# A change to a kernel

A Trainium2 kernel in raw Bass. Each change is traced through the code before it is run; then its result is given, and at the end why.

## The inputs

The reference program's inputs, by name, type and shape:

~~~text
L0_attn_x: float32 [8, 256, 256]
L0_attn_time_decay: float32 [256]
L0_attn_time_first: float32 [256]
L0_attn_time_mix_k: float32 [256]
L0_attn_time_mix_v: float32 [256]
L0_attn_time_mix_r: float32 [256]
L0_attn_Wk: float32 [256, 256]
L0_attn_Wv: float32 [256, 256]
L0_attn_Wr: float32 [256, 256]
L0_attn_Wo: float32 [256, 256]
L0_ffn_gate_w: float32 [8, 256]
L0_ffn_gate_proj: float32 [8, 176, 256]
L0_ffn_up_proj: float32 [8, 176, 256]
L0_ffn_down_proj: float32 [8, 256, 176]
L1_attn_q_w: float32 [256, 256]
L1_attn_q_b: float32 [256]
L1_attn_k_w: float32 [256, 256]
L1_attn_k_b: float32 [256]
L1_attn_v_w: float32 [256, 256]
L1_attn_v_b: float32 [256]
L1_attn_o_w: float32 [256, 256]
L1_attn_o_b: float32 [256]
L1_ffn_w1: float32 [704, 256]
L1_ffn_w2: float32 [704, 256]
L1_ffn_w3: float32 [256, 704]
~~~

## The kernel

This version passes the check below. Parts that the changes do not touch are left out, as marked.

~~~python
from contextlib import ExitStack
import concourse.bass as bass
from concourse import mybir
P = 128
F32 = mybir.dt.float32
F32R = mybir.dt.float32r
U32 = mybir.dt.uint32
I32 = mybir.dt.int32
ALU = mybir.AluOpType
ACT = mybir.ActivationFunctionType
AX_X = mybir.AxisListType.X
B, T, C = 8, 256, 256
KC = C // P
NT = T // P
E, F = 8, 176
FE = P // E
NCH = F // FE
HID = 704
NF = -(-HID // P)
# ... lines 20 to 31 left out
LOW = -1e38
MIX, U_COL, TD_COL, QB_COL = 0, 3, 4, 5
NVEC = 6
NTOK = B * T
NTILE = NTOK // P
TILES = 2 * NTOK // P + E - 1
REGION = NTOK + P
# ... lines 39 to 44 stand in the diff
EARLY = FIRST + NT * E - min(NT, MOST) - min(NT, FIRST - MOST)
HALF = 96
# ... lines 47 to 57 left out
def past(eng, sem, value):
    if value >= 1:
        eng.wait_ge(sem, value)
def build(nc, xT, x, vecs, rows, consts, mask, Wk, Wv, Wr, Wo, gate_w, w_gate, w_up, w_down,
          Wq3, Wk3, Wv3, Wo3, W1, W2, W3, out):
    ctx = ExitStack()
    with ctx:
        def sb(name, shape, dt=F32):
            return ctx.enter_context(nc.sbuf_tensor(name, shape, dt))
        def sem(name):
# ... lines 68 to 71 left out
        def halves(i):
            return bank[i][:, :].rearrange("p (k t) -> p k t", k=2)
        x1 = sb("x1", [P, NTILE, C])
        gu = sb("gu", [P, 2, KC, NCH * P])
        dn = sb("dn", [P, 2, E, C])
        kv_hi = sb("kv_hi", [P, KC, 2 * C], F32R)
        kv_lo = sb("kv_lo", [P, KC, 2 * C], F32R)
# ... lines 79 to 81 left out
        w1q = sb("w1q", [P, KC, NF * P], F32R)
        w2q = sb("w2q", [P, KC, (NF - 1) * P], F32R)
        w3q = sb("w3q", [P, NF, C], F32R)
        vec = sb("vec", [P, KC, NVEC])
# ... lines 86 to 88 left out
        before = sb("before", [P, P])
# ... lines 90 to 93 left out
        wdec = sb("wdec", [P, KC])
        unmix = sb("unmix", [P, KC, 3])
# ... lines 96 to 106 left out
        pair = sb("pair", [P, 2])
# ... lines 108 to 110 left out
        wsum = sb("wsum", [P, 3])
        thr = sb("thr", [P, 2, 3])
# ... lines 113 to 119 stand in the diff
        hot = sb("hot", [P, NTILE, 2, E])
        hots = sb("hots", [P, NT, E])
        seen = sb("seen", [P, 2, NT, E])
        hot_row = sb("hot_row", [P, NT, 2, E])
        pos_f = sb("pos_f", [P, NTILE, 2])
        rel = sb("rel", [P, 2 * NTILE])
# ... lines 126 to 133 left out
        pos = sb("pos", [P, NTILE, 2], U32)
# ... lines 135 to 150 left out
        rs = sb("rs", [P, 4, NT])
        nm = sb("nm", [P, 4, NT])
# ... lines 153 to 164 stand in the diff
            n = 1
            for d in shape:
                n *= d
            place[0] = start + n
            assert place[0] <= 12800, place[0]
            flat = arena[:, start:start + n]
            names = "abcd"[:len(shape)]
            if len(shape) == 1:
                return flat
            pat = f"p ({' '.join(names)}) -> p {' '.join(names)}"
# ... lines 175 to 182 stand in the diff
        kU = then(KC, T)
        kP = then(KC, T)
        mM = then(KC, T)
        eA = then(KC, T)
        eB = then(KC, T)
        eC = then(KC, T)
        gate = then(KC, T)
        bv = then(KC, T)
        num = then(KC, T)
        den = then(KC, T)
        nn = then(KC, T)
        dd = then(KC, T)
# ... lines 195 to 218 left out
        x3 = [then(NT, C) for _ in range(2)]
        x4 = [then(NT, C) for _ in range(2)]
        in_x, in_vec, in_small, in_gu, in_dn = map(
            sem, ("in_x", "in_vec", "in_small", "in_gu", "in_dn"))
        in_kvr = [sem(f"in_w{j}") for j in "kvr"]
        in_w12, in_w3, in_att, in_late, in_bias = map(
# ... lines 225 to 243 stand in the diff
        valid_at, where_at, taken_at = (1, 4), (2, 5), 3
        order_at, found_at, done_at = (1, 4), (2, 5), 3
        pairs_at = 4
        xt_in = [sem(f"xt{i}_in") for i in range(XT_DEPTH)]
        y_out = [sem(f"y{i}_out") for i in range(Y_DEPTH)]
        xtp_ok, xtT_ok, gu_ok, sg_ok, h_ok, hTp_ok, hT_ok, ym_ok, ysb_ok = map(
            sem, ("xtp_ok", "xtT_ok", "gu_ok", "sg_ok", "h_ok", "hTp_ok", "hT_ok", "ym_ok", "ysb_ok"))
        wsum_ok, gamma_ok, thr_ok, low_ok, quant_ok = map(
            sem, ("wsum_ok", "gamma_ok", "thr_ok", "low_ok", "quant_ok"))
        att_hi_ok, att_lo_ok, bias_hi_ok, bias_ok = map(sem, ("att_hi_ok", "att_lo_ok", "bias_hi_ok", "bias_ok"))
        got = [sem("got_even"), sem("got_odd")]
        mix0_ok, x2Tp_ok, x2h_ok, x2l_ok, kp_ok, vp_ok, qp_mm, nk_ok, ek_ok, kp1_ok, v_ok, ones8_ok = map(
            sem, ("mix0_ok", "x2Tp_ok", "x2h_ok", "x2l_ok", "kp_ok", "vp_ok", "qp_mm", "nk_ok", "ek_ok", "kp1_ok", "v_ok",
                  "ones8_ok"))
        qm_ok, eq_ok, qp_ok, kvs_ok, kvm_ok, at_ok, z_step, an_ok, anTp_ok, anT_ok, o3_ok = map(
            sem, ("qm_ok", "eq_ok", "qp_ok", "kvs_ok", "kvm_ok", "at_ok", "z_step", "an_ok", "anTp_ok",
                  "anT_ok", "o3_ok"))
        x3Tp_ok, x3h_ok, x3l_ok, f_mm, th_ok, fx_ok, fh_ok, fl_ok, w3_ok = map(
            sem, ("x3Tp_ok", "x3h_ok", "x3l_ok", "f_mm", "th_ok", "fx_ok", "fh_ok", "fl_ok", "w3_ok"))
        out_even, out_odd = sem("out_even"), sem("out_odd")
        r_ok = [sem(f"r{i}_ok") for i in range(4)]
        stat_step, dev_step = sem("stat_step"), sem("dev_step")
        mv_ok = [sem(f"mv{i}_ok") for i in range(4)]
        nm_ok = [sem(f"nm{i}_ok") for i in range(4)]
        x_ok = [sem(f"x{i}_ok") for i in range(4)]
# ... lines 269 to 274 left out
        def tiles_of(b):
            return slice(NT * b, NT * (b + 1))
        def chunk(d):
            return slice(d * P, (d + 1) * P)
        block = ctx.enter_context(nc.Block())
        @block.sync
        def _(sp):
            sp.dma_start(raw_kvr[:, 0, :, :], chunked(Wk)).then_inc(in_kvr[0], 16)
            sp.dma_start(xs[0][:, :, 1:], xT_v[0]).then_inc(in_xsb[0], 16)
            for j, w in ((1, Wv), (2, Wr)):
                sp.dma_start(raw_kvr[:, j, :, :], chunked(w)).then_inc(in_kvr[j], 16)
            sp.dma_start(xs[1][:, :, 1:], xT_v[1]).then_inc(in_xsb[1], 16)
# ... lines 287 to 289 left out
            for b in range(2):
                sp.dma_start(x1[:, tiles_of(b), :], x_v[b]).then_inc(in_x0, 16)
            sp.wait_ge(in_small, 48)
            for b in range(2, B):
                sp.dma_start(x1[:, tiles_of(b), :], x_v[b]).then_inc(in_x, 16)
            def later(b):
                if b < 4:
# ... lines 297 to 303 stand in the diff
                        sp.dma_start(dn[(c - 5) * FE:(c - 4) * FE, 1, :, :], dn_v[c]).then_inc(in_dn, 16)
                if b == 5:
                    for i, w in enumerate((W1, W2)):
                        sp.dma_start(raw12[:, i, :, :], chunked(w)).then_inc(in_w12, 16)
                if b == 6:
                    last = HID // P
                    sp.dma_start(raw3[:, 0:last, :], chunked(W3[0:last * P, :])).then_inc(in_w3, 16)
                    for p0 in (0, LEFT):
                        sp.dma_start(raw3[p0:p0 + LEFT, last, :], W3[last * P:HID, :]).then_inc(in_w3, 16)
# ... lines 313 to 319 stand in the diff
                return sp.value_load(table[0:1, T_BASE + i:T_BASE + i + 1], min_val=0, max_val=ROWS - P)
            def load(i):
# ... lines 322 to 328 stand in the diff
                load(i)
            sp.wait_ge(zero_ok, 1)
# ... lines 331 to 335 left out
            sp.wait_ge(scat2_ok, 16 * 2 * NT * (B - FULL_AT))
            sp.wait_ge(pad_ok, 16 * E)
            for i in range(FIRST, TILES):
                load(i)
                if i == FIRST + 3:
# ... lines 341 to 343 left out
                    for j in range(3):
                        sp.dma_start(bias_raw[:, j * C:(j + 1) * C],
                                     rows[j:j + 1, :].broadcast_to([P, C])).then_inc(in_bias, 16)
            for b in range(B):
                sp.wait_ge(x_ok[3], b + 1)
# ... lines 349 to 352 left out
        def _(pe):
# ... lines 354 to 357 left out
            def split(left, right):
                (lh, ll), (rh, rl) = left, right
                return (lh, rh), (lh, rl), (ll, rh)
            def transposes(src, dst):
                for t in range(NT):
                    for k in range(KC):
                        last = pe.transpose(dst[:, k, chunk(t)], src[:, t, chunk(k)], ident)
# ... lines 365 to 380 stand in the diff
                if b == 0:
                    pe.wait_ge(in_small, 48)
                past(pe, r_ok[0], b)
                for t in range(NT):
                    last = product(halves(4)[:, t, :], [(nn[:, k, chunk(t)], wo1[:, k, :]) for k in range(KC)])
                last.then_inc(o1_ok, 1)
            def turn_x1(b):
                if b == 0:
                    pe.wait_ge(in_small, 48)
                pe.wait_ge(x_ok[0], b + 1)
                past(pe, x1T_ok, b)
                transposes(x1[:, tiles_of(b), :], halves(5)).then_inc(x1Tp_ok, 1)
            def logits(b):
# ... lines 394 to 397 left out
                if b == B - 1:
                    pe.wait_ge(row_ok, b)
# ... lines 400 to 405 left out
            def rank(b):
                pe.wait_ge(seen1_ok, b + 1)
                if b == 0:
                    pe.wait_ge(cleared, 1)
                    pe.wait_ge(before_ok, 1)
# ... lines 411 to 421 left out
                last.then_inc(rank_ok, 1)
# ... lines 423 to 433 left out
            def a_slot(s):
                old, now, new = s - 2, s - 1, s + 1
# ... lines 436 to 442 stand in the diff
                    logits(old)
                if 0 <= now < B - 1:
                    output(now)
                if 0 <= new < B:
                    past(pe, cv_ok, new - 1)
                    project(new, 1, halves(1 + new % 2), vp_mm)
# ... lines 449 to 452 left out
                if 0 <= new < B:
                    past(pe, gate_ok, new)
                    project(new, 2, halves(3), rp_mm)
            pe.wait_ge(cleared, 1)
            for i in range(WARM):
                pe.matmul(bank[7][:, 0:P], ones[:, :], ones[:, :], start=True, stop=True)
            for s in range(-1, B - 1):
# ... lines 460 to 466 stand in the diff
                for k in range(KC):
                    last = pe.transpose(bank[BANK_XT][:, chunk(k)], xt[:, i % XT_DEPTH, chunk(k)], ident)
# ... lines 469 to 475 left out
            def gate_up(i, e):
                pe.wait_ge(xtT_ok, i + 1)
                past(pe, h_ok, i - 1)
                if i == 0:
                    pe.wait_ge(in_gu, 32)
                    pe.wait_ge(cv_ok, B - 1)
                if i == 1:
                    pe.wait_ge(gate_ok, B)
# ... lines 484 to 488 left out
            def turn_hidden(i):
                pe.wait_ge(h_ok, i + 1)
                past(pe, hT_ok, i)
                if i == 0:
                    pe.wait_ge(row_ok, FULL_AT + 1)
                for q, c0 in enumerate((0, F - HALF)):
                    last = pe.transpose(bank[BANK_HT][0:HALF, chunk(q)], h[:, i % 2, c0:c0 + HALF], ident)
                last.then_inc(hTp_ok, 1)
            def down(i, e):
                pe.wait_ge(hT_ok, i + 1)
# ... lines 499 to 505 stand in the diff
                                     start=q == 0, stop=q == 1)
                last.then_inc(ym_ok, 1)
# ... lines 508 to 713 left out
        def _(act):
            def copy(dst, src):
                return act.activation(dst, src, ACT.Copy)
            def normalise(i, src, dst, value):
                act.wait_ge(nm_ok[i], value)
                for t in range(NT):
                    last = act.activation(dst[:, t, :], src[:, t, :], ACT.Identity, bias=nm[:, i, t:t + 1],
                                          scale=rs[:, i, t:t + 1])
# ... lines 722 to 740 stand in the diff
                last.then_inc(ku_ok, 1)
            def copy_x1T(b):
                act.wait_ge(x1Tp_ok, b + 1)
                past(act, lg_ok, b)
                copy(x1T[:, :, :], halves(5)).then_inc(x1T_ok, 1)
            def exponentials(s):
                act.wait_ge(barg_ok, s + 1)
                act.activation(eB[:, :, 0:T - 1], eB[:, :, 0:T - 1], ACT.Exp).then_inc(bexp_ok, 1)
                act.wait_ge(aarg_ok, s + 1)
                if s == 0:
                    act.wait_ge(wdec_ok, 1)
                for k in range(KC):
                    last = act.activation(eA[:, k, 0:T - 1], eA[:, k, 0:T - 1], ACT.Exp, bias=wdec[:, k:k + 1])
                last.then_inc(aexp_ok, 1)
# ... lines 755 to 771 stand in the diff
                if 0 <= old:
                    copy_x1T(old)
# ... lines 774 to 785 stand in the diff
            def turned(i):
                act.wait_ge(xtp_ok, i + 1)
                past(act, gu_ok, i - 1)
                copy(xtT[:, i % 2, :], bank[BANK_XT][:, 0:C]).then_inc(xtT_ok, 1)
# ... lines 790 to 793 left out
            def evacuate(i):
                act.wait_ge(ym_ok, i + 1)
                past(act, y_out[i % Y_DEPTH], 16 * (i // Y_DEPTH))
                copy(ysb[:, i % Y_DEPTH, :], bank[BANK_Y][:, 0:C]).then_inc(ysb_ok, 1)
# ... lines 798 to 807 left out
            def prepare(i):
# ... lines 809 to 811 left out
                if i == 5:
                    copy(kv_hi[:, 1, :], raw_kv[:, 1, :]).then_inc(att_hi_ok, 1)
                if i == 6:
                    copy(q_hi[:, :, :], raw_q[:, :, :]).then_inc(att_hi_ok, 1)
                if i == 7:
                    act.wait_ge(in_bias, 48)
                    copy(bias_hi[:, :], bias_raw[:, :])
# ... lines 819 to 826 stand in the diff
            normalise_x1(B - 2)
            turned(2)
            copy_x1T(B - 2)
            act.preload_act_table_set("silu_and_others")
# ... lines 831 to 841 left out
            def x2_high(b):
                act.wait_ge(x2Tp_ok, b + 1)
                past(act, qp_mm, b)
                copy(xT_hi[:, :, :], halves(4)).then_inc(x2h_ok, 1)
# ... lines 846 to 853 left out
            def tanh_half(b, p):
# ... lines 855 to 861 left out
                act.activation(dst, gate_in, ACT.Tanh, scale=0.5).then_inc(th_ok, 1)
# ... lines 863 to 890 left out
            def c_slot(s):
# ... lines 892 to 899 left out
                if attn:
                    act.wait_ge(qm_ok, s + 1)
                    act.activation(eq[:, :, :], eq[:, :, :], ACT.Exp).then_inc(eq_ok, 1)
# ... lines 903 to 928 left out
        def _(dve):
            stats_done = [0]
            def statistics(i, dst, value):
# ... lines 932 to 939 left out
                    last = dve.bn_aggr(mv[:, i, t, :], st[:, i, t, :])
# ... lines 941 to 953 stand in the diff
            dve.wait_ge(in_vec, 16)
            dve.tensor_scalar(unmix[:, :, :], vec[:, :, MIX:MIX + 3], -1.0, 1.0, ALU.mult, ALU.add).then_inc(unmix_ok, 1)
            dve.tensor_scalar(qb1[:, :], vec[:, :, QB_COL], 1.0, None, ALU.add)
# ... lines 957 to 979 stand in the diff
                dve.tensor_tensor(eC[:, :, :], kU[:, :, :], mM[:, :, :], ALU.subtract).then_inc(carg_ok, 1)
            def finish_y(b):
                dve.wait_ge(inv_ok, b + 1)
                dve.wait_ge(z_ok, b + 1)
                dve.tensor_tensor(nn[:, :, :], nn[:, :, :], dd[:, :, :], ALU.mult).then_inc(y_ok, 1)
            def states(s):
                v = halves(1 + s % 2)
                dve.wait_ge(bexp_ok, s + 1)
# ... lines 988 to 1000 stand in the diff
                past(dve, o1_ok, s)
# ... lines 1002 to 1034 stand in the diff
                dve.wait_ge(route_step, 4 * b + 3)
                if b == 0:
                    dve.wait_ge(consts_f, 2)
                past(dve, seen_ok, b)
                dve.tensor_tensor(seen[:, b % 2, 1, :], seen[:, b % 2, 0, :], hots[:, 0, :], ALU.add).then_inc(seen1_ok, 1)
                dve.wait_ge(seen1_ok, b + 1)
                dve.tensor_tensor(seen[:, (b + 1) % 2, 0, :], seen[:, b % 2, 1, :], hots[:, 1, :],
                                  ALU.add).then_inc(seen_ok, 1)
            def positions(b):
                dve.wait_ge(rank_ok, b + 1)
                ranks = bank[7][:, 0:NT * E] if b <= FULL_AT else bank[6][:, 2 * E:2 * E + NT * E]
                dve.tensor_tensor(hot_row[:, :, :, :], hot[:, tiles_of(b), :, :],
                                  ranks.rearrange("p (t e) -> p t e", t=NT).unsqueeze(2).broadcast_to([P, NT, 2, E]),
# ... lines 1048 to 1055 stand in the diff
                dve.tensor_tensor(x1[:, tiles_of(b), :], halves(4), x1[:, tiles_of(b), :], ALU.add).then_inc(r_ok[0], 1)
                statistics(0, x1[:, tiles_of(b), :], b + 1)
            def pairs():
                dve.wait_ge(in_small, 48)
                dve.wait_ge(consts_f, 4)
                dve.tensor_reduce(pick_e[:, :], ident.rearrange("p (l e) -> p e l", e=E), AX_X, ALU.add)
                dve.tensor_reduce(pick_l[:, :], ident.rearrange("p (l e) -> p l e", e=E), AX_X, ALU.add).then_inc(pair_step, 1)
                dve.wait_ge(pair_step, 1)
                dve.tensor_tensor(pair_e[:, :], pick_e[:, :], iota8, ALU.mult)
                dve.tensor_tensor(pair_l[:, :], pick_l[:, :], full16[:, :], ALU.mult).then_inc(pair_step, 1)
                dve.wait_ge(pair_step, 2)
                dve.tensor_reduce(pair[:, 0:1], pair_e[:, :], AX_X, ALU.add)
                dve.tensor_reduce(lev0[:, :], pair_l[:, :], AX_X, ALU.add).then_inc(pair_step, 1)
                dve.wait_ge(pair_step, 3)
                dve.tensor_scalar(lev1[:, :], lev0[:, :], 1.0, float(P), ALU.mult, ALU.add)
                dve.scalar_tensor_tensor(pair[:, 1:2], pair[:, 0:1], float(REGION), lev0[:, :], ALU.mult,
                                         ALU.add).then_inc(pair_step, 1)
            def a_slot(s):
                old, now = s - 2, s - 1
# ... lines 1075 to 1080 stand in the diff
                if 0 <= now:
                    residual(now)
                outputs(s)
                if 0 <= old:
                    positions(old)
            def tile_counts(j, counts):
                step = 5 * j
                dve.tensor_tensor(counted[:, j, :], counts, pick_e[:, :], ALU.mult).then_inc(table_step, 1)
                dve.wait_ge(table_step, step + 1)
                dve.tensor_reduce(count[:, j:j + 1], counted[:, j, :], AX_X, ALU.add).then_inc(table_step, 1)
                dve.wait_ge(table_step, step + 2)
            def tile_places(j, where, rank_of):
                step = 5 * j
                dve.wait_ge(looked_ok, order_at[j])
                dve.tensor_copy(order[:, j:j + 1], rank_of).then_inc(table_step, 1)
                dve.tensor_scalar(vals[:, j, :], pair[:, :], valid[:, j:j + 1], None, ALU.mult).then_inc(table_step, 1)
                dve.wait_ge(table_step, step + 4)
# ... lines 1098 to 1124 left out
            def hidden(i):
                dve.wait_ge(sg_ok, i + 1)
                past(dve, hTp_ok, i - 1)
                dve.tensor_tensor(h[:, i % 2, :], sg[:, i % 2, :], bank[BANK_GU[i % 2]][:, F:2 * F],
                                  ALU.mult).then_inc(h_ok, 1)
# ... lines 1130 to 1134 left out
            def token_slots(step):
                def tokens(a):
                    return a.rearrange("p n j -> p (n j)")
                def by_expert(a):
                    return a.unsqueeze(2).broadcast_to([P, 2 * NTILE, E])
                def by_token(a):
                    return a.unsqueeze(1).broadcast_to([P, 2 * NTILE, E])
                def stepped(op):
# ... lines 1143 to 1187 stand in the diff
                if i in (6, 7):
                    if i == 6:
# ... lines 1190 to 1204 left out
                if 12 <= i < 16:
# ... lines 1206 to 1212 left out
                    parts = ([(w1q[:, k, 0:HID], slice(0, HID))] if j == 0 else
                             [(w2q[:, k, :], slice(0, whole)), (w1q[:, k, HID:], slice(whole, HID))])
                    for dst, cols in parts:
                        last = dve.scalar_tensor_tensor(dst, raw12[:, j, k, cols], thr[:, 0, j:j + 1], below[:, cols],
# ... lines 1217 to 1223 stand in the diff
                    dve.wait_ge(quant_ok, 4)
                    dve.tensor_scalar(qtmp[:, f, :], raw3[:, f, :], thr[:, 1, 2:3], 0.5, ALU.is_lt, ALU.mult)
                    dve.tensor_scalar(raw3[:, f, :], raw3[:, f, :], thr[:, 0, 2:3], 0.5, ALU.is_gt,
                                      ALU.mult).then_inc(low_ok, 1)
# ... lines 1228 to 1233 left out
                if i == 28:
                    dve.wait_ge(bias_hi_ok, 1)
                    low = slice(64, P)
                    dve.tensor_tensor(biases[low, :], bias_raw[low, :], bias_hi[low, :].bitcast(F32),
                                      ALU.subtract).then_inc(bias_ok, 1)
# ... lines 1239 to 1251 left out
            def x2_low(b):
                dve.wait_ge(x2h_ok, b + 1)
                dve.tensor_tensor(xT_lo[:, :, :], halves(4), xT_hi[:, :, :].bitcast(F32), ALU.subtract).then_inc(x2l_ok, 1)
# ... lines 1255 to 1411 left out
        def _(pool):
            devs_done = [0]
            def deviation(i, value):
# ... lines 1415 to 1419 left out
                pool.tensor_tensor(rs[:, i, :], ve[:, i, :], neghalf[:, :], ALU.pow).then_inc(dev_step, 1)
# ... lines 1421 to 1425 left out
            pool.memset(zero[:, :], 0.0).then_inc(zero_ok, 1)
            pool.iota(iota_i[:, 0:E], [[REGION, E]], 0, 0).then_inc(consts_i, 1)
            pool.wait_ge(consts_i, 1)
            pool.tensor_copy(region0[:, :], iota_i[:, 0:E]).then_inc(consts_f, 1)
            pool.wait_ge(consts_f, 1)
            pool.tensor_scalar(region_back[:, :], region0[:, :], -1.0 / P, None, ALU.mult)
            pool.tensor_scalar(seen[:, 0, 0, :], region0[:, :], 1.0 / P, None, ALU.mult).then_inc(consts_f, 1)
            pool.iota(iota_i[:, 0:16], [[P, 16]], 0, 0).then_inc(consts_i, 1)
            pool.wait_ge(consts_i, 2)
            pool.tensor_copy(full16[:, :], iota_i[:, 0:16]).then_inc(consts_f, 1)
            pool.wait_ge(consts_f, 3)
            pool.iota(iota_i[:, :], [[1, TILES]], 0, 0).then_inc(consts_i, 1)
            pool.wait_ge(consts_i, 3)
            pool.tensor_copy(slot_no[:, :], iota_i[:, :]).then_inc(consts_f, 1)
            pool.memset(pick[:, :].bitcast(F32), 0.0).then_inc(pick_ok, 1)
# ... lines 1441 to 1453 stand in the diff
                            out=xg, out_offset=bass.IndirectOffsetOnAxis(ap=pos[:, n, j:j + 1], axis=0),
                            in_=x1[:, n, :], in_offset=None).then_inc(scat_ok if b < FULL_AT else scat2_ok, 16)
# ... lines 1456 to 1500 left out
def kernel(**inputs):
# ... lines 1502 to 1511 left out
    vec = np.stack([a["L0_attn_time_mix_k"], a["L0_attn_time_mix_v"], a["L0_attn_time_mix_r"],
# ... lines 1513 to 1545 left out
~~~

## The check

Each version is built for the chip and then run in the instruction-level simulator with its race detector on. The run must end, and the outputs must be finite and agree with the reference within bounds. A version can fail by a data race, a semaphore race, a deadlock, NaN or inf, wrong values, a read of memory that it has not written, or a refusal by the build. The simulator fills memory that was never written with NaN and refuses most reads of bytes that still belong to an earlier tile.

## Change 1, to the kernel above

~~~diff
--- before.py
+++ after.py
@@ -39,6 +39,8 @@
 ROWS = E * REGION
 LEVELS = P // E
 FULL_AT = 5
+GATED = B - 2
+SIGMOID_FLOOR = 40.0
 FIRST = -(-(2 * FULL_AT * T - E * (P - 1)) // P)
 SECOND = TILES - FIRST
 MOST = FULL_AT * T // P
@@ -113,7 +115,9 @@
         ident = cst[:, 0, :]
         iota8 = cst[:, 1, :].rearrange("p (e j) -> p e j", j=FE)[:, :, 0]
         mx8 = sb("mx8", [P, NT, 8])
-        ix8 = sb("ix8", [P, NT, 8], U32)
+        ix8 = sb("ix8", [P, NTILE, 8], U32)
+        floor = sb("floor", [P, 1])
+        negone = sb("negone", [P, NT])
         sel = sb("sel", [P, NTILE, 2])
         gap = sb("gap", [P, NT])
         topw = sb("topw", [P, NTILE, 2])
@@ -153,12 +157,16 @@
         raw_kvr = sb("raw_kvr", [P, 3, KC, C])
         raw12 = sb("raw12", [P, 2, KC, HID])
         raw3 = sb("raw3", [P, NF, C])
-        xT_hi = sb("xT_hi", [P, KC, T], F32R)
-        xT_lo = sb("xT_lo", [P, KC, T], F32R)
-        x3_hi = sb("x3_hi", [P, KC, T], F32R)
-        x3_lo = sb("x3_lo", [P, KC, T], F32R)
+        moving = [sb(name, [P, KC * (1 + T)], F32R) for name in ("xT_hi", "xT_lo", "x3_hi", "x3_lo")]
+        xT_hi, xT_lo, x3_hi, x3_lo = (m[:, 0:KC * T].rearrange("p (k t) -> p k t", k=KC) for m in moving)
+        xs_hi, xs_lo = ([m[:, :].rearrange("p (k t) -> p k t", k=KC) for m in moving[a::2]] for a in range(2))
         fh = sb("fh", [P, 2, 2, T], F32R)
         fl = sb("fl", [P, 2, 2, T], F32R)
+        def mixing(w, names):
+            flat = w[tuple([slice(None)] * (1 + len(names.split())))].rearrange(f"p {names} -> p ({names})")
+            return flat[:, 0:2 * KC * C].rearrange("p (a c) -> p a c", c=C)
+        wA_hi = [mixing(kv_hi, "a b"), mixing(fh, "a b c"), mixing(w1q, "a b")]
+        wA_lo = [mixing(kv_lo, "a b"), mixing(fl, "a b c"), mixing(w3q, "a b")]
         arena = sb("arena", [P, 12800])
         place = [0]
         def at(start, shape):
@@ -175,8 +183,8 @@
             return flat.rearrange(pat, **{k: v for k, v in zip(names[:-1], shape[:-1])})
         def then(*shape):
             return at(place[0], shape)
-        wA = at(0, (3, 2 * KC, C))
-        xs = [then(KC, 1 + T) for _ in range(2)]
+        wfull = at(0, (KC, T))
+        xs = [at(3 * 2 * KC * C, (KC, 1 + T)), then(KC, 1 + T)]
         wo1 = then(KC, C)
         gw = then(KC, E)
         kS = then(KC, 1 + T)
@@ -225,19 +233,19 @@
             sem, ("in_w12", "in_w3", "in_att", "in_late", "in_bias"))
         in_xsb = [sem("in_xs_even"), sem("in_xs_odd")]
         in_x0 = sem("in_x0")
-        cleared, zero_ok, pick_ok, in_dnz, consts_i, consts_f, before_ok, rows_ok = map(
-            sem, ("cleared", "zero_ok", "pick_ok", "in_dnz", "consts_i", "consts_f", "before_ok", "rows_ok"))
-        unmix_ok, decay_e, wdec_ok, wcur_ok, wprev_ok = map(
-            sem, ("unmix_ok", "decay_e", "wdec_ok", "wcur_ok", "wprev_ok"))
-        kp_mm, vp_mm, rp_mm, k_ok, ku_ok, wkv_step, carg_ok, barg_ok, aarg_ok = map(
-            sem, ("kp_mm", "vp_mm", "rp_mm", "k_ok", "ku_ok", "wkv_step", "carg_ok", "barg_ok", "aarg_ok"))
-        cexp_ok, aexp_ok, bexp_ok, gate_ok, state_ok, cv_ok, d_ok, z_ok, ln_ok, inv_ok, y_ok = map(
+        cleared, zero_ok, pick_ok, consts_i, consts_f, before_ok, rows_ok = map(
+            sem, ("cleared", "zero_ok", "pick_ok", "consts_i", "consts_f", "before_ok", "rows_ok"))
+        unmix_ok, decay_e, wdec_ok, whigh_ok, wlow_ok = map(
+            sem, ("unmix_ok", "decay_e", "wdec_ok", "whigh_ok", "wlow_ok"))
+        kp_mm, vp_mm, rp_mm, xsh_ok, xsl_ok, ku_ok, wkv_step, carg_ok, barg_ok, aarg_ok = map(
+            sem, ("kp_mm", "vp_mm", "rp_mm", "xsh_ok", "xsl_ok", "ku_ok", "wkv_step", "carg_ok", "barg_ok", "aarg_ok"))
+        cexp_ok, aexp_ok, bexp_ok, gate_ok, state_ok, cv_ok, d_ok, z_ok, act_step, inv_ok, y_ok = map(
             sem, ("cexp_ok", "aexp_ok", "bexp_ok", "gate_ok", "state_ok", "cv_ok", "d_ok", "z_ok",
-                  "ln_ok", "inv_ok", "y_ok"))
+                  "act_step", "inv_ok", "y_ok"))
         o1_ok, x1Tp_ok, x1T_ok, lg_ok, route_step, gap_ok, ix_ok, seen1_ok, seen_ok = map(
             sem, ("o1_ok", "x1Tp_ok", "x1T_ok", "lg_ok", "route_step", "gap_ok", "ix_ok", "seen1_ok", "seen_ok"))
-        rank_ok, row_ok, pos_ok, tanh_ok, topw_ok, scat_ok, scat2_ok = map(
-            sem, ("rank_ok", "row_ok", "pos_ok", "tanh_ok", "topw_ok", "scat_ok", "scat2_ok"))
+        rank_ok, row_ok, pos_ok, odds_ok, topw_ok, scat_ok, scat2_ok = map(
+            sem, ("rank_ok", "row_ok", "pos_ok", "odds_ok", "topw_ok", "scat_ok", "scat2_ok"))
         total_ok, table_step, asked_ok, looked_ok, table_ok, pad_ok, pads_ok, pair_step, packed_step, ypos_ok = map(
             sem, ("total_ok", "table_step", "asked_ok", "looked_ok", "table_ok", "pad_ok", "pads_ok", "pair_step",
                   "packed_step", "ypos_ok"))
@@ -297,7 +305,7 @@
                     w = (w_gate, w_up)[b - 2]
                     sp.dma_start(gu[:, b - 2, :, :], w.rearrange("p (k n) -> p k n", k=KC)).then_inc(in_gu, 16)
                 if b == 4:
-                    sp.wait_ge(in_dnz, 1)
+                    sp.wait_ge(cleared, 2)
                     for c in range(6):
                         sp.dma_start(dn[c * FE:(c + 1) * FE, 0, :, :], dn_v[c]).then_inc(in_dn, 16)
                     for c in range(6, NCH):
@@ -313,7 +321,7 @@
                     sp.dma_start(msk[:, :, :], mask).then_inc(in_late, 16)
                     sp.dma_start(wo3[:, :, :], chunked(Wo3)).then_inc(in_late, 16)
             for b in range(2, B):
-                sp.wait_ge(rp_mm, b - 1)
+                sp.wait_ge(xsl_ok, b - 1)
                 sp.dma_start(xs[b % 2][:, :, 1:], xT_v[b]).then_inc(in_xsb[b % 2], 16)
                 later(b)
             def row(i):
@@ -322,7 +330,6 @@
                 past(sp, xtp_ok, i - XT_DEPTH + 1)
                 r0 = row(i)
                 sp.dma_start(xt[:, i % XT_DEPTH, :], xg[bass.ds(r0, P), :]).then_inc(xt_in[i % XT_DEPTH], 16)
-            sp.wait_ge(rp_mm, B)
             sp.wait_ge(table_ok, 1)
             sp.wait_ge(scat_ok, 16 * 2 * NT * FULL_AT)
             for i in range(FIRST):
@@ -365,16 +372,14 @@
                 return last
             def project(b, j, dst, done):
                 if j == 0:
-                    pe.wait_ge(in_xsb[b % 2], 16 * (b // 2 + 1))
+                    pe.wait_ge(xsl_ok, b + 1)
                 if b == 0:
-                    pe.wait_ge(cleared, 1)
-                    pe.wait_ge(wcur_ok, j + 1)
-                    pe.wait_ge(wprev_ok, j + 1)
-                s = xs[b % 2]
+                    pe.wait_ge(wlow_ok, j + 1)
                 for d in range(KC):
                     last = product(dst[:, d, :], [
-                        (wA[:, j, lag * KC + k, chunk(d)], s[:, k, 1 - lag:1 - lag + T])
-                        for k in range(KC) for lag in range(2)])
+                        pair for k in range(KC) for lag in range(2)
+                        for pair in split([w[j][:, lag * KC + k, chunk(d)] for w in (wA_hi, wA_lo)],
+                                          [s[b % 2][:, k, 1 - lag:1 - lag + T] for s in (xs_hi, xs_lo)])])
                 last.then_inc(done, 1)
             def output(b):
                 pe.wait_ge(y_ok, b + 1)
@@ -436,7 +441,6 @@
                 if 0 <= old < B:
                     turn_x1(old)
                 if 0 <= new < B:
-                    past(pe, k_ok, new)
                     past(pe, ku_ok, new)
                     project(new, 0, halves(0), kp_mm)
                 if 0 <= old < B:
@@ -460,7 +464,6 @@
                 a_slot(s)
             def turn(i):
                 if i == 0:
-                    pe.wait_ge(k_ok, B)
                     pe.wait_ge(ku_ok, B)
                 pe.wait_ge(xt_in[i % XT_DEPTH], 16 * (i // XT_DEPTH + 1))
                 past(pe, xtT_ok, i)
@@ -499,7 +502,7 @@
                 past(pe, ysb_ok, i)
                 if i == 0:
                     pe.wait_ge(in_dn, 16 * NCH)
-                    pe.wait_ge(in_dnz, 1)
+                    pe.wait_ge(cleared, 2)
                     pe.wait_ge(cv_ok, B)
                 for q in range(2):
                     last = pe.matmul(bank[BANK_Y][:, 0:C], hT[0:HALF, i % 2, q, :], dn[0:HALF, q, bass.ds(e, 1), :],
@@ -722,19 +725,36 @@
                 last.then_inc(x_ok[i], 1)
             act.dma_start(vec[:, :, :], vecs).then_inc(in_vec, 16)
             act.wait_ge(in_vec, 16)
+            act.preload_act_table_set("natural_log_exp_and_others")
             act.activation(wdec[:, :], vec[:, :, TD_COL], ACT.Exp).then_inc(decay_e, 1)
-            for j in range(3):
+            act.wait_ge(unmix_ok, 1)
+            def weights_high(j):
                 act.wait_ge(in_kvr[j], 16)
                 for k in range(KC):
-                    last = act.activation(wA[:, j, k, :], raw_kvr[:, j, k, :], ACT.Copy,
-                                          scale=vec[:, k, MIX + j:MIX + j + 1])
-                last.then_inc(wcur_ok, 1)
+                    act.activation(wA_hi[j][:, k, :], raw_kvr[:, j, k, :], ACT.Copy,
+                                   scale=vec[:, k, MIX + j:MIX + j + 1])
+                    last = act.activation(wA_hi[j][:, KC + k, :], raw_kvr[:, j, k, :], ACT.Copy,
+                                          scale=unmix[:, k, j:j + 1])
+                last.then_inc(whigh_ok, 1)
+            def xs_high(b):
+                act.wait_ge(in_xsb[b % 2], 16 * (b // 2 + 1))
+                past(act, rp_mm, b - 1)
+                copy(xs_hi[b % 2][:, :, 1:], xs[b % 2][:, :, 1:]).then_inc(xsh_ok, 1)
+            steps = [0]
+            def stepped(op):
+                op.then_inc(act_step, 1)
+                steps[0] += 1
+                act.wait_ge(act_step, steps[0])
+            weights_high(0)
+            xs_high(0)
+            weights_high(1)
+            weights_high(2)
             def keys(b):
                 act.wait_ge(kp_mm, b + 1)
                 past(act, carg_ok, b)
                 if b == 0:
                     act.wait_ge(cleared, 1)
-                copy(kS[:, :, 1:], halves(0)).then_inc(k_ok, 1)
+                copy(kS[:, :, 1:], halves(0))
                 for k in range(KC):
                     last = act.activation(kU[:, k, :], halves(0)[:, k, :], ACT.Identity,
                                           bias=vec[:, k, U_COL:U_COL + 1])
@@ -755,17 +775,23 @@
                 act.wait_ge(carg_ok, s + 1)
                 act.activation(eC[:, :, :], eC[:, :, :], ACT.Exp).then_inc(cexp_ok, 1)
                 act.wait_ge(rp_mm, s + 1)
-                past(act, z_ok, s)
-                act.activation(gate[:, :, :], halves(3), ACT.Tanh, scale=0.5).then_inc(gate_ok, 1)
+                past(act, d_ok, s)
+                stepped(act.activation(gate[:, :, :], halves(3), ACT.Relu, bias=floor[:, :]))
+                act.activation(gate[:, :, :], gate[:, :, :], ACT.Exp, bias=floor[:, :], scale=-1.0).then_inc(gate_ok, 1)
+            def odds(b):
+                act.wait_ge(route_step, 4 * b + 1)
+                past(act, topw_ok, 3 * b)
+                for t in range(NT):
+                    last = act.activation(gap[:, t:t + 1], mx8[:, t, 0:1], ACT.Exp, bias=mx8[:, t, 1:2], scale=-1.0)
+                last.then_inc(odds_ok, 1)
             def gaps(b):
-                act.wait_ge(gap_ok, b + 1)
-                act.activation(gap[:, :], gap[:, :], ACT.Tanh, scale=0.5).then_inc(tanh_ok, 1)
+                act.wait_ge(gap_ok, b - GATED + 1)
+                act.activation(gap[:, :], gap[:, :], ACT.Tanh, scale=0.5).then_inc(odds_ok, 1)
             def normalise_x1(b):
                 normalise(0, x1[:, tiles_of(b), :], x1[:, tiles_of(b), :], b + 1)
             def reciprocal(s):
                 act.wait_ge(d_ok, s + 1)
-                act.activation(dd[:, :, :], dd[:, :, :], ACT.Ln, scale=2.0).then_inc(ln_ok, 1)
-                act.wait_ge(ln_ok, s + 1)
+                stepped(act.activation(dd[:, :, :], dd[:, :, :], ACT.Ln))
                 act.activation(dd[:, :, :], dd[:, :, :], ACT.Exp, scale=-1.0).then_inc(inv_ok, 1)
             def a_slot(s):
                 old, now, new = s - 2, s - 1, s + 1
@@ -774,12 +800,13 @@
                 if 0 <= s:
                     exponentials(s)
                 keys(new)
+                if s + 2 < B:
+                    xs_high(s + 2)
                 if 0 <= old:
-                    gaps(old)
+                    odds(old)
                 if 0 <= now:
                     normalise_x1(now)
                 if 0 <= s:
-                    act.preload_act_table_set("natural_log_exp_and_others")
                     reciprocal(s)
             for s in range(-1, B - 1):
                 a_slot(s)
@@ -819,8 +846,7 @@
                     copy(biases[0:64, :], bias_raw[0:64, :]).then_inc(bias_hi_ok, 1)
             copy_x1T(B - 3)
             exponentials(B - 1)
-            gaps(B - 3)
-            act.preload_act_table_set("natural_log_exp_and_others")
+            odds(B - 3)
             turned(0)
             reciprocal(B - 1)
             turned(1)
@@ -941,13 +967,17 @@
                 last.then_inc(mv_ok[i], 1)
             dve.memset(ones[:, :], 1.0)
             dve.memset(kS[:, :, 0:1], LOW)
-            for buf in xs:
-                dve.memset(buf[:, :, 0:1], 0.0)
-            dve.memset(num[:, :, 0:1], 0.0)
-            dve.memset(den[:, :, 0:1], 0.0)
+            for buf in xs_hi + xs_lo:
+                dve.memset(buf[:, :, 0:1].bitcast(F32), 0.0)
+            for buf in (eA, eB, bv):
+                dve.memset(buf[:, 0, T - 1:T], 0.0)
+            dve.memset(num[:, 0, 0:1], 0.0)
+            dve.memset(den[:, 0, 0:1], 0.0)
             dve.memset(eps[:, :], LN_EPS)
+            dve.memset(floor[:, :], SIGMOID_FLOOR)
+            dve.memset(negone[:, :], -1.0)
             dve.memset(neghalf[:, :], -0.5).then_inc(cleared, 1)
-            dve.memset(dn[0:FE, 1, :, :], 0.0).then_inc(in_dnz, 1)
+            dve.memset(dn[0:FE, 1, :, :], 0.0).then_inc(cleared, 1)
             dve.wait_ge(pick_ok, 1)
             dve.memset(pick[0:1, :].bitcast(F32), 1.0)
             dve.memset(pick[64:65, :].bitcast(F32), 1.0).then_inc(rows_ok, 1)
@@ -957,23 +987,40 @@
             dve.wait_ge(decay_e, 1)
             dve.tensor_scalar(wdec[:, :], wdec[:, :], -1.0, None, ALU.mult).then_inc(wdec_ok, 1)
             dve.wait_ge(unmix_ok, 1)
-            for j in range(3):
+            def weights_low(j):
                 dve.wait_ge(in_kvr[j], 16)
+                dve.wait_ge(whigh_ok, j + 1)
                 for k in range(KC):
-                    last = dve.tensor_scalar(wA[:, j, KC + k, :], raw_kvr[:, j, k, :], unmix[:, k, j:j + 1], None,
-                                             ALU.mult)
-                last.then_inc(wprev_ok, 1)
+                    dve.scalar_tensor_tensor(wA_lo[j][:, k, :], raw_kvr[:, j, k, :], vec[:, k, MIX + j:MIX + j + 1],
+                                             wA_hi[j][:, k, :].bitcast(F32), ALU.mult, ALU.subtract)
+                    last = dve.scalar_tensor_tensor(wA_lo[j][:, KC + k, :], raw_kvr[:, j, k, :], unmix[:, k, j:j + 1],
+                                                    wA_hi[j][:, KC + k, :].bitcast(F32), ALU.mult, ALU.subtract)
+                last.then_inc(wlow_ok, 1)
+            def xs_low(b):
+                dve.wait_ge(xsh_ok, b + 1)
+                dve.tensor_tensor(xs_lo[b % 2][:, :, 1:], xs[b % 2][:, :, 1:], xs_hi[b % 2][:, :, 1:].bitcast(F32),
+                                  ALU.subtract).then_inc(xsl_ok, 1)
+            weights_low(0)
+            xs_low(0)
+            weights_low(1)
+            weights_low(2)
             dve.wait_ge(wdec_ok, 1)
+            for k in range(KC):
+                last = dve.tensor_copy(wfull[:, k, :], wdec[:, k:k + 1].broadcast_to([P, T]))
+            last.then_inc(wdec_ok, 1)
+            dve.wait_ge(wdec_ok, 2)
+            dve.memset(wfull[:, 1, 0:1], LOW).then_inc(wdec_ok, 1)
+            xs_low(1)
+            dve.wait_ge(wdec_ok, 3)
             dve.wait_ge(cleared, 1)
+            def row(a, lo, hi):
+                return a[:, :, :].rearrange("p k t -> p (k t)")[:, lo:hi]
             def exponents(s):
-                dve.wait_ge(k_ok, s + 1)
                 dve.wait_ge(ku_ok, s + 1)
                 dve.tensor_tensor(kP[:, :, :], kU[:, :, :], kS[:, :, 0:T], ALU.max).then_inc(wkv_step, 1)
                 dve.wait_ge(wkv_step, 4 * s + 1)
-                for k in range(KC):
-                    last = dve.tensor_tensor_scan(mM[:, k, :], wdec[:, k:k + 1].broadcast_to([P, T]), kP[:, k, :], LOW,
-                                                  ALU.add, ALU.max)
-                last.then_inc(wkv_step, 1)
+                dve.tensor_tensor_scan(row(mM, 0, KC * T), row(wfull, 0, KC * T), row(kP, 0, KC * T), LOW, ALU.add,
+                                       ALU.max).then_inc(wkv_step, 1)
                 dve.wait_ge(wkv_step, 4 * s + 2)
                 dve.tensor_tensor(eB[:, :, 0:T - 1], kS[:, :, 1:T], mM[:, :, 1:T], ALU.subtract).then_inc(barg_ok, 1)
                 dve.tensor_tensor(eA[:, :, 0:T - 1], mM[:, :, 0:T - 1], mM[:, :, 1:T], ALU.subtract).then_inc(aarg_ok, 1)
@@ -988,13 +1035,12 @@
                 dve.wait_ge(vp_mm, s + 1)
                 dve.tensor_tensor(bv[:, :, 0:T - 1], eB[:, :, 0:T - 1], v[:, :, 0:T - 1], ALU.mult).then_inc(wkv_step, 1)
                 dve.wait_ge(aexp_ok, s + 1)
-                for k in range(KC):
-                    dve.tensor_tensor_scan(den[:, k, 1:T], eA[:, k, 0:T - 1], eB[:, k, 0:T - 1], 0.0, ALU.mult, ALU.add)
+                past(dve, d_ok, s)
+                dve.tensor_tensor_scan(row(den, 1, KC * T), row(eA, 0, KC * T - 1), row(eB, 0, KC * T - 1), 0.0, ALU.mult,
+                                       ALU.add)
                 dve.wait_ge(wkv_step, 4 * s + 3)
-                for k in range(KC):
-                    last = dve.tensor_tensor_scan(num[:, k, 1:T], eA[:, k, 0:T - 1], bv[:, k, 0:T - 1], 0.0, ALU.mult,
-                                                  ALU.add)
-                last.then_inc(state_ok, 1)
+                dve.tensor_tensor_scan(row(num, 1, KC * T), row(eA, 0, KC * T - 1), row(bv, 0, KC * T - 1), 0.0, ALU.mult,
+                                       ALU.add).then_inc(state_ok, 1)
             def outputs(s):
                 v = halves(1 + s % 2)
                 dve.wait_ge(cexp_ok, s + 1)
@@ -1002,33 +1048,35 @@
                 dve.tensor_tensor(nn[:, :, :], eC[:, :, :], v, ALU.mult).then_inc(cv_ok, 1)
                 dve.wait_ge(state_ok, s + 1)
                 past(dve, y_ok, s)
-                dve.tensor_tensor(dd[:, :, :], den[:, :, :], eC[:, :, :], ALU.add).then_inc(d_ok, 1)
+                dve.tensor_tensor(dd[:, :, :], den[:, :, :], eC[:, :, :], ALU.add).then_inc(wkv_step, 1)
                 dve.wait_ge(cv_ok, s + 1)
-                dve.tensor_tensor(nn[:, :, :], num[:, :, :], nn[:, :, :], ALU.add).then_inc(wkv_step, 1)
+                dve.tensor_tensor(nn[:, :, :], num[:, :, :], nn[:, :, :], ALU.add).then_inc(z_ok, 1)
                 dve.wait_ge(wkv_step, 4 * s + 4)
                 dve.wait_ge(gate_ok, s + 1)
-                dve.scalar_tensor_tensor(nn[:, :, :], gate[:, :, :], 1.0, nn[:, :, :], ALU.add,
-                                         ALU.mult).then_inc(z_ok, 1)
+                dve.scalar_tensor_tensor(dd[:, :, :], gate[:, :, :], 1.0, dd[:, :, :], ALU.add,
+                                         ALU.mult).then_inc(d_ok, 1)
             def choose(b):
                 dve.wait_ge(lg_ok, b + 1)
+                past(dve, odds_ok, min(b, GATED))
                 lg = bank[6][:, 0:NT * E].rearrange("p (t e) -> p t e", t=NT)
                 for t in range(NT):
                     last = dve.max(mx8[:, t, :], lg[:, t, :])
                 last.then_inc(route_step, 1)
                 dve.wait_ge(route_step, 4 * b + 1)
                 for t in range(NT):
-                    last = dve.max_index(ix8[:, t, :], mx8[:, t, :], lg[:, t, :])
+                    last = dve.max_index(ix8[:, NT * b + t, :], mx8[:, t, :], lg[:, t, :])
                 last.then_inc(ix_ok, 1)
-                past(dve, topw_ok, b)
-                dve.tensor_tensor(gap[:, :], mx8[:, :, 1], mx8[:, :, 0], ALU.subtract).then_inc(gap_ok, 1)
+                if b >= GATED:
+                    dve.wait_ge(topw_ok, 3 * b)
+                    dve.tensor_tensor(gap[:, :], mx8[:, :, 1], mx8[:, :, 0], ALU.subtract).then_inc(gap_ok, 1)
                 dve.wait_ge(ix_ok, b + 1)
                 if b == 0:
                     dve.wait_ge(in_small, 48)
                 past(dve, rank_ok, b)
                 dve.tensor_tensor(hot[:, tiles_of(b), :, :],
                                   iota8.unsqueeze(1).unsqueeze(1).broadcast_to([P, NT, 2, E]),
-                                  ix8[:, :, 0:2].unsqueeze(3).broadcast_to([P, NT, 2, E]), ALU.is_equal).then_inc(route_step, 1)
-                dve.tensor_copy(sel[:, tiles_of(b), :], ix8[:, :, 0:2])
+                                  ix8[:, tiles_of(b), 0:2].unsqueeze(3).broadcast_to([P, NT, 2, E]),
+                                  ALU.is_equal).then_inc(route_step, 1)
                 dve.wait_ge(route_step, 4 * b + 2)
                 dve.tensor_tensor(hots[:, :, :], hot[:, tiles_of(b), 0, :], hot[:, tiles_of(b), 1, :],
                                   ALU.add).then_inc(route_step, 1)
@@ -1048,8 +1096,6 @@
                                   ALU.mult).then_inc(row_ok, 1)
                 dve.wait_ge(row_ok, b + 1)
                 dve.tensor_reduce(pos_f[:, tiles_of(b), :], hot_row[:, :, :, :], AX_X, ALU.add).then_inc(route_step, 1)
-                dve.wait_ge(route_step, 4 * b + 4)
-                dve.tensor_copy(pos[:, tiles_of(b), :], pos_f[:, tiles_of(b), :]).then_inc(pos_ok, 1)
             def residual(b):
                 dve.wait_ge(o1_ok, b + 1)
                 dve.wait_ge(*((in_x0, 32) if b < 2 else (in_x, 16 * (B - 2))))
@@ -1075,6 +1121,8 @@
                 exponents(s)
                 if 0 <= now:
                     finish_y(now)
+                if s + 2 < B:
+                    xs_low(s + 2)
                 states(s)
                 if 0 <= old:
                     choose(old)
@@ -1143,45 +1191,47 @@
                     op.then_inc(packed_step, 1)
                 past(dve, packed_step, step)
                 if step == 0:
+                    stepped(dve.tensor_copy(sel[:, :, :], ix8[:, :, 0:2]))
+                if step == 1:
                     stepped(dve.scalar_tensor_tensor(rel[:, :], tokens(sel[:, :, :]), -float(REGION), tokens(pos_f[:, :, :]),
                                                      ALU.mult, ALU.add))
-                if step == 1:
+                if step == 2:
                     stepped(dve.tensor_tensor(lev_hot[:, :, :], rel[:, :].unsqueeze(2).broadcast_to([P, 2 * NTILE, LEVELS]),
                                               full16[:, :].unsqueeze(1).broadcast_to([P, 2 * NTILE, LEVELS]), ALU.is_ge))
-                if step == 2:
+                if step == 3:
                     stepped(dve.tensor_reduce(lev_of[:, :], lev_hot[:, :, :], AX_X, ALU.add))
-                if step == 3:
+                if step == 4:
                     stepped(dve.tensor_scalar(lev_of[:, :], lev_of[:, :], 1.0, -1.0, ALU.mult, ALU.add))
-                if step == 4:
+                if step == 5:
                     stepped(dve.tensor_tensor(before_e[:, :, :], by_expert(tokens(sel[:, :, :])), by_token(iota8), ALU.is_gt))
-                if step == 5:
+                if step == 6:
                     stepped(dve.tensor_tensor(before_e[:, :, :], before_e[:, :, :], by_expert(lev_of[:, :]), ALU.add))
-                if step == 6:
+                if step == 7:
                     stepped(dve.tensor_tensor(mixed[:, :, :], before_e[:, :, :], by_token(done[:, :]), ALU.min))
-                if step == 7:
+                if step == 8:
                     stepped(dve.tensor_reduce(slot_a[:, :], mixed[:, :, :], AX_X, ALU.add))
-                if step == 8:
+                if step == 9:
                     stepped(dve.tensor_tensor(mixed[:, :, :], before_e[:, :, :], by_token(done[:, :]), ALU.max))
-                if step == 9:
+                if step == 10:
                     stepped(dve.tensor_tensor(mixed[:, :, :], mixed[:, :, :], by_token(ntile[:, :]), ALU.min))
-                if step == 10:
+                if step == 11:
                     stepped(dve.tensor_reduce(slot_b[:, :], mixed[:, :, :], AX_X, ALU.add))
-                if step == 11:
+                if step == 12:
                     stepped(dve.tensor_tensor(mixed[:, :, :], hot[:, :, :, :].rearrange("p n j e -> p (n j) e"),
                                               by_token(done[:, :]), ALU.mult))
-                if step == 12:
+                if step == 13:
                     stepped(dve.tensor_reduce(done_of[:, :], mixed[:, :, :], AX_X, ALU.add))
-                if step == 13:
+                if step == 14:
                     stepped(dve.tensor_tensor(done_of[:, :], done_of[:, :], lev_of[:, :], ALU.is_gt))
-                if step == 14:
+                if step == 15:
                     stepped(dve.tensor_tensor(slot_a[:, :], slot_a[:, :], slot_b[:, :], ALU.subtract))
-                if step == 15:
+                if step == 16:
                     stepped(dve.tensor_tensor(slot_a[:, :], slot_a[:, :], done_of[:, :], ALU.mult))
-                if step == 16:
+                if step == 17:
                     stepped(dve.scalar_tensor_tensor(rel[:, :], lev_of[:, :], -float(P), rel[:, :], ALU.mult, ALU.add))
-                if step == 17:
+                if step == 18:
                     stepped(dve.tensor_tensor(slot_a[:, :], slot_a[:, :], slot_b[:, :], ALU.add))
-                if step == 18:
+                if step == 19:
                     dve.scalar_tensor_tensor(tokens(ypos[:, :, :]), slot_a[:, :], float(P), rel[:, :], ALU.mult,
                                              ALU.add).then_inc(ypos_ok, 1)
             def prepare(i):
@@ -1217,7 +1267,7 @@
                                                         ALU.is_gt, ALU.subtract)
                     last.then_inc(quant_ok, 1)
                 if 16 <= i < 21:
-                    for step in range(4 * (i - 16), min(19, 4 * (i - 15))):
+                    for step in range(4 * (i - 16), min(20, 4 * (i - 15))):
                         token_slots(step)
                 if 21 <= i < 24:
                     f = slice(2 * (i - 21), 2 * (i - 20))
@@ -1441,13 +1491,22 @@
             pool.wait_ge(cleared, 1)
             pool.affine_select(before[:, :], ones[:, :], [[1, P]], ALU.is_gt, 0.0, 0, -1).then_inc(before_ok, 1)
             def weights(b):
-                pool.wait_ge(tanh_ok, b + 1)
-                for j, w in enumerate((-0.5, 0.5)):
-                    last = pool.tensor_scalar(topw[:, tiles_of(b), j], gap[:, :], w, 0.5, ALU.mult, ALU.add)
-                last.then_inc(topw_ok, 1)
+                pool.wait_ge(odds_ok, b + 1)
+                if b >= GATED:
+                    for j, w in enumerate((-0.5, 0.5)):
+                        pool.tensor_scalar(topw[:, tiles_of(b), j], gap[:, :], w, 0.5, ALU.mult,
+                                           ALU.add).then_inc(topw_ok, 1 + j)
+                    return
+                pool.tensor_scalar(topw[:, tiles_of(b), 1], gap[:, :], 1.0, None, ALU.add).then_inc(topw_ok, 1)
+                pool.wait_ge(topw_ok, 3 * b + 1)
+                pool.tensor_tensor(topw[:, tiles_of(b), 0], topw[:, tiles_of(b), 1], negone[:, :], ALU.pow).then_inc(topw_ok, 1)
+                pool.wait_ge(topw_ok, 3 * b + 2)
+                pool.tensor_tensor(topw[:, tiles_of(b), 1], topw[:, tiles_of(b), 0], gap[:, :], ALU.mult).then_inc(topw_ok, 1)
             def scatter(b):
+                pool.wait_ge(route_step, 4 * b + 4)
+                pool.tensor_copy(pos[:, tiles_of(b), :], pos_f[:, tiles_of(b), :]).then_inc(pos_ok, 1)
+                pool.wait_ge(x_ok[0], b + 1)
                 pool.wait_ge(pos_ok, b + 1)
-                pool.wait_ge(x_ok[0], b + 1)
                 for n in range(NT * b, NT * (b + 1)):
                     for j in range(2):
                         pool.indirect_dma_start(
~~~

### Trace

1. Hunks in order.
   - Constants `GATED=6`, `SIGMOID_FLOOR=40`; `ix8` grows to NTILE; new `floor`, `negone`.
   - `moving` buffers (514 columns) carry xT/x3 and `xs_hi`/`xs_lo`; `wA_hi`/`wA_lo` overlay kv, fh/fl, w1q/w3q; `wfull` replaces `wA` in the arena.
   - Semaphores renamed or new: `xsh_ok`, `xsl_ok`, `whigh_ok`, `wlow_ok`, `act_step`, `odds_ok`; `in_dnz` folds into `cleared`.
   - SP: xs reload gated by `xsl_ok`; `rp_mm` wait dropped before xt loads.
   - PE: `project` uses three split products.
   - ACT: weights and xs high parts, gate by Relu/Exp, `odds`, reciprocal, one table set.
   - DVE: low parts, joined scans, outputs reordered, `choose`, `positions`, `token_slots`.
   - Pool: `weights` by pow, `pos` conversion.

2. Shapes. `fh` has 2·2·256 = 1024 columns per partition, exactly `2*KC*C`; `kv_hi` has 1024; `w1q` 1536; `w3q` 1536. All slices fit. `xs_hi` is moving[0] and moving[2], `xs_lo` moving[1] and moving[3], each 2×257 = 514. In the arena `wfull` sets place to 512, then `xs[0]` is at 3·4·256 = 3072, where it stood before, so later places are unchanged.

3. Does an overlay meet its later user? PE reads `kv_hi` until `project(7, 0)`. The shown ACT copy into `kv_hi[:, 1, :]` is in `prepare(5)`, after tile work that PE issues after its projections. `w1q` is written at `12 <= i < 16`. The lines that first write `kv_hi[:, 0, :]` and `fh` are left out; by name both belong to later stages.

4. Who writes the zero columns? DVE memsets `buf[:, :, 0:1]` through `bitcast(F32)` before `cleared`, the form already used for `pick`. PE still has `pe.wait_ge(cleared, 1)` before the WARM loop, so the removal inside `project` leaves the order intact. `cleared` reaches 1 and then 2, both from DVE in order; the dn DMAs and `down` wait for 2.

5. xs rotation. `xs_high(2)` waits `in_xsb[0]` ≥ 32 and `rp_mm` ≥ 1, which is the last read of batch 0's `xs_hi[0]`. `xs_low(2)` follows `xsh_ok` ≥ 3, inheriting that. SP reloads `xs[0]` for b=2 at `xsl_ok` ≥ 1, after both readers. For b=7: `rp_mm` ≥ 6 and `xsl_ok` ≥ 6. PE `project(b,0)` waits `xsl_ok` ≥ b+1. Closed.

6. Could the new waits form a cycle? DVE slot s stops in `xs_low(s+2)` on ACT `xs_high(s+2)`, which comes after `keys(s+1)`. That needs PE `project(s+1,0)`, whose `xsl_ok` ≥ s+2 came from DVE slot s-1, and `carg_ok` ≥ s+1 from `exponents(s)`, already issued. `exponentials(s)` needs `d_ok` ≥ s, from `outputs(s-1)`. `rp_mm` ≥ s+1 is PE slot s-1, whose `output(s-2)` needs `finish_y(s-2)` from DVE slot s-1. At the start, ACT waits `unmix_ok`, which DVE gives before `decay_e`; `xs_low(1)` needs `keys(0)`, hence `wlow_ok` 1 and `xsl_ok` 1, already given. No cycle appears.

7. Joined scans. mM: at flat index 256 `wfull` is LOW, so LOW plus state loses to kP = kU and the second half restarts. `wdec_ok` counts 1, 2, 3 on DVE, with waits between the copies, the memset and the scan. den: index 256 takes eA[0,255]=0 and eB[0,255]=0, memset once and never rewritten, since the shown ACT and DVE writes stop at T-1; den[1,0] becomes 0. num does the same through `bv`. Column 0 of k=0 is memset. Every byte is written.

8. `wkv_step` is kP 4s+1, mM 4s+2, bv 4s+3, dd 4s+4: four per trip, matching the waits. num's former reader now signals `z_ok`, but `past(dve, d_ok, s)` before the scans waits on a later instruction of the strict FIFO DVE queue. `finish_y` waits `inv_ok` and `z_ok`; dd is refilled after `y_ok` ≥ s. The gate buffer is rewritten after `d_ok` ≥ s. Closed.

9. Values. Relu(x+40) then exp(40-that) is exp(-x) for x ≥ -40, so dd = (den + eC)·(1+e^-x); Ln and Exp(-) give its inverse, matching the old half-tanh with `scale=2.0`. `stepped` waits `act_step` between the dependent ACT instructions, for Relu→Exp and Ln→Exp. `floor` is written before `cleared`, awaited in `keys(0)`.

10. Weights: gap = e^(l2-l1), weight 0 = (1+gap)^-1, weight 1 = weight 0·gap. `topw_ok` rises 3 per batch: three single increments, or 1+2 for b ≥ 6. `odds(b)` waits 3b, `choose(6)` 18, `choose(7)` 21. Does an unprinted wait still count one per batch? No printed line shows one. The Pool waits 3b+1 and 3b+2 separate its dependent instructions. `negone` precedes `cleared`, awaited by Pool.

11. mx8 reuse: `choose(b)` waits `odds_ok` ≥ min(b,6). For b=7 the earlier mx8 readers of b=6 are `max_index` and the gap subtract, both DVE. `gaps(6)` waits `gap_ok` ≥ 1, which counts from GATED. `odds` runs for old 0..4 and B-3 = 5, so exactly b < 6.

12. `pos`: Pool waits `route_step` ≥ 4b+4, given by pos_f, converts in SBUF, and waits `pos_ok` before the scatter. `sel` is now filled in step 0 from the full `ix8`, all of which persists. Steps run 4(i-16) to min(20, 4(i-15)) over five trips: 20, with `packed_step` equal to the step number.

13. Does dropping `sp.wait_ge(rp_mm, B)` expose xt? PE no longer reads the arena's xs or weights; xs is read last by ACT and DVE for b=7 in slot 5, and DVE has `xsh_ok`. `wfull` is read by `exponents(7)`. Whether xt lies over columns 0..511, and where `table_ok` stands against that scan, is in left-out lines, so this stays a residual risk.

14. `split` takes each list pair as (hi, lo) and returns hi·hi, hi·lo, lo·hi. All operands are F32R written as F32R by ACT or DVE; 256 moving columns into one half bank are within the 512 limit.

15. Forecast: no fault follows from the printed lines. The riskiest access is the rewrite of `xs_hi[b % 2]`, closed by `past(act, rp_mm, b - 1)`; behind it stands the unseen placement of xt against `wfull`. The version should pass.

Verdict before the run: it passes the check (chance of passing: 73 in 100).

### Result

The version passed the check.

## Why change 1 passed

A near version failed with a semaphore race:

~~~text
SemaphoreRace: DVE (I-6236) increments semaphore 160:pos_ok from 2 to 3 and is not ordered after Pool (I-7522)'s wait for it >= 2, which can be met by Pool (I-7518) (incremented it to 2) and also by this update: on hardware the wait may pass after either.
~~~

From that version to this one:

~~~diff
--- before.py
+++ after.py
@@ -780,5 +780,5 @@
                 act.activation(gate[:, :, :], gate[:, :, :], ACT.Exp, bias=floor[:, :], scale=-1.0).then_inc(gate_ok, 1)
             def odds(b):
-                act.wait_ge(route_step, 3 * b + 1)
+                act.wait_ge(route_step, 4 * b + 1)
                 past(act, topw_ok, 3 * b)
                 for t in range(NT):
@@ -1063,5 +1063,5 @@
                     last = dve.max(mx8[:, t, :], lg[:, t, :])
                 last.then_inc(route_step, 1)
-                dve.wait_ge(route_step, 3 * b + 1)
+                dve.wait_ge(route_step, 4 * b + 1)
                 for t in range(NT):
                     last = dve.max_index(ix8[:, NT * b + t, :], mx8[:, t, :], lg[:, t, :])
@@ -1078,8 +1078,8 @@
                                   ix8[:, tiles_of(b), 0:2].unsqueeze(3).broadcast_to([P, NT, 2, E]),
                                   ALU.is_equal).then_inc(route_step, 1)
-                dve.wait_ge(route_step, 3 * b + 2)
+                dve.wait_ge(route_step, 4 * b + 2)
                 dve.tensor_tensor(hots[:, :, :], hot[:, tiles_of(b), 0, :], hot[:, tiles_of(b), 1, :],
                                   ALU.add).then_inc(route_step, 1)
-                dve.wait_ge(route_step, 3 * b + 3)
+                dve.wait_ge(route_step, 4 * b + 3)
                 if b == 0:
                     dve.wait_ge(consts_f, 2)
@@ -1096,5 +1096,5 @@
                                   ALU.mult).then_inc(row_ok, 1)
                 dve.wait_ge(row_ok, b + 1)
-                dve.tensor_reduce(pos_f[:, tiles_of(b), :], hot_row[:, :, :, :], AX_X, ALU.add).then_inc(pos_ok, 1)
+                dve.tensor_reduce(pos_f[:, tiles_of(b), :], hot_row[:, :, :, :], AX_X, ALU.add).then_inc(route_step, 1)
             def residual(b):
                 dve.wait_ge(o1_ok, b + 1)
@@ -1504,8 +1504,8 @@
                 pool.tensor_tensor(topw[:, tiles_of(b), 1], topw[:, tiles_of(b), 0], gap[:, :], ALU.mult).then_inc(topw_ok, 1)
             def scatter(b):
-                pool.wait_ge(pos_ok, 2 * b + 1)
+                pool.wait_ge(route_step, 4 * b + 4)
                 pool.tensor_copy(pos[:, tiles_of(b), :], pos_f[:, tiles_of(b), :]).then_inc(pos_ok, 1)
                 pool.wait_ge(x_ok[0], b + 1)
-                pool.wait_ge(pos_ok, 2 * b + 2)
+                pool.wait_ge(pos_ok, b + 1)
                 for n in range(NT * b, NT * (b + 1)):
                     for j in range(2):
~~~

The place where it could most easily have broken is the handover of `pos_f` from DVE to Pool. In `positions`, the `tensor_reduce` into `pos_f` ends, as it did before the change, in `.then_inc(route_step, 1)`, the fourth DVE increment of the batch. Pool's `pool.wait_ge(route_step, 4 * b + 4)` can therefore first be met only by that reduce. The Pool `tensor_copy` into `pos` is then the only printed increment of `pos_ok`, and `pool.wait_ge(pos_ok, b + 1)` has one possible source.

In the near version the same reduce ended in `.then_inc(pos_ok, 1)`, so DVE and Pool shared `pos_ok`, with waits at `2 * b + 1` and `2 * b + 2`. For b = 0 Pool waits for 2, meant for its own copy (Pool I-7518). The next reduce, likely that of b = 1 (DVE I-6236), also raises `pos_ok`, and nothing orders it after Pool's wait (I-7522) or after the copy's increment that this wait counts. Had it come first, the value would be 2 before the copy of `pos` was done, and Pool's wait would not show that the copy was done; that outcome was not run.

The rule behind the message, for a `>=` wait: an increment that the wait does not count but that could meet it in place of one that it counts must be ordered after that wait or after the increments that the wait counts. A pass in the simulator settles nothing about the chip.

The trace in hindsight. The forecast was right. Two sentences of the trace are too wide, and neither bears on the result. Step 13 says that PE no longer reads the arena's weights, which holds for the former `wA` only, since `wo1 = then(KC, C)` is in the arena and `output` still reads it. Step 14 says that all operands are written as F32R, while the zero columns of `xs_hi` and `xs_lo` are written through `bitcast(F32)`, as step 4 notes. Step 12 decided the handover: it quoted `route_step` ≥ 4b+4 and the `pos_ok` wait before the scatter, but did not say that `pos_ok` now has a single incrementing engine, the exact property that the near version lacked. Recounted, `wkv_step` rises 4 and `topw_ok` 3 per batch, `choose` waits at 18 and 21, and the five trips of `token_slots` cover 20 steps. Steps 3 and 13 rested on left-out lines: the first writers of `kv_hi[:, 0, :]` and `fh`, the place of `xt`, and `table_ok`. Step 10 relied on no unprinted `topw_ok` wait. The pass settles these doubts for the simulated run only.

To carry over. When a change moves one half of a producer and consumer chain to another engine, list every engine that increments each semaphore in the chain, and check that no later batch's increment from the other engine can meet an earlier wait.
